# A change to a kernel

A Trainium2 kernel in raw Bass. Each change is traced through the code before it is run; then its result is given, and at the end why.

## The inputs

From the reference program:

~~~python
kernel_name = 'mk_metaformer_d1_conv_nchw128_r2_27ddea'
_drawn_inputs = setup_inputs
def setup_inputs(seed: int=0):
    np.random.seed(seed)
    _w = jnp.asarray
    def _rec_inputs():
        import jax
        import jax.numpy as jnp
        _gk = jax.random.key(seed)
        x = -7.109e-05 + 0.9999 * jax.random.normal(jax.random.fold_in(_gk, 1), (8, 64, 128, 128), jnp.float32)
        return x
    x = _rec_inputs()
    def _L0_conv_setup():
        import jax, jax.numpy as jnp
        import numpy as np
        C = 64
        GROUPS = 8
        EPS = 1e-05
        key = jax.random.key(seed)
        ks = jax.random.split(key, 7)
        x = jax.random.normal(ks[0], (8, C, 128, 128), dtype=jnp.float32)
        gn_w = jax.random.normal(ks[1], (C,), dtype=jnp.float32) * 0.02 + 1.0
        gn_b = jax.random.normal(ks[2], (C,), dtype=jnp.float32) * 0.02
        w1 = jax.random.normal(ks[3], (C, C), dtype=jnp.float32) * (1.0 / np.sqrt(C))
        b1 = jax.random.normal(ks[4], (C,), dtype=jnp.float32) * 0.02
        w2 = jax.random.normal(ks[5], (C, C), dtype=jnp.float32) * (1.0 / np.sqrt(C))
        b2 = jax.random.normal(ks[6], (C,), dtype=jnp.float32) * 0.02
        return {'x': x, 'gn_w': gn_w, 'gn_b': gn_b, 'w1': w1, 'b1': b1, 'w2': w2, 'b2': b2}
    _L0_conv_all = _L0_conv_setup()
    _L0_conv_in = {k: v for k, v in _L0_conv_all.items() if k in ('gn_w', 'gn_b', 'w1', 'b1', 'w2', 'b2')}
    del _L0_conv_all
    def _L0_ffn_setup():
        import jax, jax.numpy as jnp
        import numpy as np
        B, S, D, E, H, O, K = (256, 1024, 64, 32, 256, 64, 8)
        key = jax.random.key(seed)
        k0, k1, k2, k3 = jax.random.split(key, 4)
        x = jax.random.normal(k0, (B, S, D), dtype=jnp.float32)
        gate_w = jax.random.normal(k1, (E, D), dtype=jnp.float32) * (1.0 / np.sqrt(D))
        gate_b = jnp.zeros((E,), dtype=jnp.float32)
        weight1 = jax.random.uniform(k2, (E, D + 1, H), dtype=jnp.float32, minval=-1.0, maxval=1.0) * (1.0 / np.sqrt(D + 1))
        weight2 = jax.random.uniform(k3, (E, H + 1, O), dtype=jnp.float32, minval=-1.0, maxval=1.0) * (1.0 / np.sqrt(H + 1))
        return {'x': x, 'gate_w': gate_w, 'gate_b': gate_b, 'weight1': weight1, 'weight2': weight2}
    _L0_ffn_all = _L0_ffn_setup()
    _L0_ffn_in = {k: v for k, v in _L0_ffn_all.items() if k in ('gate_w', 'gate_b', 'weight1', 'weight2')}
    del _L0_ffn_all
    return {'x': x, 'L0_conv_gn_w': _L0_conv_in['gn_w'], 'L0_conv_gn_b': _L0_conv_in['gn_b'], 'L0_conv_w1': _L0_conv_in['w1'], 'L0_conv_b1': _L0_conv_in['b1'], 'L0_conv_w2': _L0_conv_in['w2'], 'L0_conv_b2': _L0_conv_in['b2'], 'L0_ffn_gate_w': _L0_ffn_in['gate_w'], 'L0_ffn_gate_b': _L0_ffn_in['gate_b'], 'L0_ffn_weight1': _L0_ffn_in['weight1'], 'L0_ffn_weight2': _L0_ffn_in['weight2']}
def setup_inputs(seed=0):
    import zlib
    import numpy as np
    out = dict(_drawn_inputs(seed))
    spreads = {'L0_ffn_gate_b': (0.0, 0.8)}
    factors = {'L0_conv_gn_w': 7.238,
     'L0_conv_gn_b': 8.0,
     'L0_conv_b1': 21.524,
     'L0_conv_b2': 5.331,
     'L0_ffn_gate_w': 8.0,
     'L0_ffn_weight1': 8.0,
     'L0_ffn_weight2': 8.0}
    for name, (base, spread) in spreads.items():
        noise = np.random.default_rng([zlib.crc32(name.encode()), seed]).standard_normal(out[name].shape)
        drawn = base * np.exp(spread * noise) if base else spread * noise
        out[name] = jnp.asarray(drawn.astype(out[name].dtype))
    for name, factor in factors.items():
        out[name] = (out[name] * factor).astype(out[name].dtype)
    return out
~~~

## The kernel

This version passes the check below. Parts that the changes do not touch are left out, as marked.

~~~python
from contextlib import ExitStack
import concourse.bass as bass
from concourse import mybir
F32 = mybir.dt.float32
F32R = mybir.dt.float32r
U32 = mybir.dt.uint32
ALU = mybir.AluOpType
ACT = mybir.ActivationFunctionType
AX = mybir.AxisListType
P = 128
C = 64
HALVES = 2
NB = 8
PIX = 128 * 128
HW = PIX // HALVES
CH = 512
SUB = 256
NCH = HW // CH
GRP = 4
NG = NCH // GRP
NE = 32
K = 8
HID = 256
EPS_C = 1e-6
EPS = 1e-5
GN_GROUP = 8
GATHERS = K * NE // P
SHARED = 5
ORDER = (0, 5, 1, 6, 2, 7, 3, 4)
PIECES = 4
PIECE = HW // 2 // PIECES
CAND = PIECES * K
MRG = 2 * CAND + PIECES
STEPS = NCH + 1
L_AT = {1: (0, 1), 2: (2, 3), 3: (4, 5), 8: (6, 7)}
C_AT = {s: tuple(range(GRP * (s - 4), GRP * (s - 3))) for s in range(4, 8)}
S_AT = {9: (0, 1), 10: (2, 3, 4, 5), 11: (6, 7, 8, 9), 12: (10, 11, 12, 13), 13: (14, 15)}
ADD_AT = {10: (0, 1), 11: (2, 3), 12: (4, 5), 13: (6, 7), 14: (8,), 15: (9,), 16: (10, 11)}
LATE_ADD_AT = {0: 12, 1: 13, 2: 14, 3: 15}
MAX_AT, FIND_AT, EXP_AT = {1: 0, 4: 1, 6: 2, 8: 3}, {2: 0, 5: 1, 7: 2, 10: 3}, {3: 0, 6: 1, 8: 2, 11: 3}
SUMX_AT = {0: (0, 1), 1: (2,), 2: (3,)}
PAIR_AT, NORM_AT = (10, 12, 14), (8, 9, 10)
MEAN_AT, RSTD_AT, GN_AT, MERGE_AT = 3, 8, 13, 11
NL, NSPREAD = 2 * PIECES, 2 * NCH
def spreads(s, p1, tl):
    def of(t):
        return ([("L", k) for k in L_AT.get(t, ())] if tl else []) + \
               ([("C", k) for k in C_AT.get(t, ())] + [("S", k) for k in S_AT.get(t, ())] if p1 else [])
    return of(s), sum(len(of(t)) for t in range(s))
def spread_pairs(it):
    if isinstance(it, int):
        return ((it + 1) * NSPREAD if it < 1 else
                2 * NSPREAD + (NL + NSPREAD) * min(it - 1, 6) + NL * max(it - 7, 0)) // 2
    return NSPREAD + (NL + NSPREAD) // 2 * (it - 1)
def chunk_of(s):
    return GRP * (s % GRP) + s // GRP
def spread_at(it, kind, k, p1, tl):
    every = [job for s in range(STEPS) for job in spreads(s, p1, tl)[0]]
    i = every.index((kind, k))
    return i % 2, spread_pairs(it) + i // 2 + 1
def mk_metaformer_kernel(nc, x, gn_w, gn_b, w1T, b1, w2T, b2, gateT, gate_b, e_w1, e_w2, *outs):
    ctx = ExitStack()
    with ctx:
        def sb(name, shape, dt=F32):
            return ctx.enter_context(nc.sbuf_tensor(name, shape, dt))
        def bank(name):
            return ctx.enter_context(nc.psum_tensor(name, [P, CH], F32))
        def sem(name):
            return ctx.enter_context(nc.semaphore(name))
        xs = [sb(f"xs{i}", [P, HW]) for i in range(2)]
        us = [sb(f"us{i}", [P, HW]) for i in range(2)]
        lg = [sb(f"lg{i}", [P, HW // 2]) for i in range(2)]
# ... lines 73 to 77 left out
        ident = sb("ident", [P, P])
        stat_w = sb("stat_w", [P, 8, 32])
        spread = sb("spread", [P, 16 * 64], F32R)
        second = sb("second", [P, 1])
        gsel = sb("gsel", [P, P])
# ... lines 83 to 100 left out
        lnv, y0, ta, tb = (sb(n, [P, SUB]) for n in ("lnv", "y0", "ta", "tb"))
# ... lines 102 to 133 left out
        def batches(ap):
            return ap.rearrange("p (b g c) -> p b g c", b=NB, g=GATHERS)
# ... lines 136 to 139 left out
        ew1 = us[0][0:C + 1, :].rearrange("d (e n) -> d e n", e=NE)
        ew2 = xs[0][:, 0:NE * 2 * C].rearrange("p (e k o) -> p e k o", e=NE, k=2)
        eb2 = gbd[0:NE, :]
# ... lines 143 to 161 left out
        w_in, x_in = sem("w_in"), [sem(f"x_in{m}") for m in range(NG)]
        const_p, const_v, const_d, const_t = sem("const_p"), sem("const_v"), sem("const_d"), sem("const_t")
        sumx_done, mean_ready, mean_steps = sem("sumx_done"), sem("mean_ready"), sem("mean_steps")
# ... lines 165 to 172 left out
        sqx_done, grp_done = sem("sqx_done"), sem("grp_done")
# ... lines 174 to 184 left out
        ew_in, l1_done, gelu_done, l2_done = (sem(n) for n in ("ew_in", "l1_done", "gelu_done", "l2_done"))
        eo_ready, ob_done, diag_ready = (sem(n) for n in ("eo_ready", "ob_done", "diag_ready"))
        pxr_done, eq_ready, z_done, add_done, row_ready = (
            sem(n) for n in ("pxr_done", "eq_ready", "z_done", "add_done", "row_ready"))
        pex_done, ebias_ready = sem("pex_done"), sem("ebias_ready")
        pool_steps, const_steps = sem("pool_steps"), sem("const_steps")
        x_h = x.rearrange("b c (h m q n) -> b h c m q n", h=HALVES, m=GRP, q=NG)
        out_ts = [o.rearrange("b (h j p t) c -> b j p h (t c)", h=HALVES, j=NCH, p=P) for o in outs]
        out_rows = [o.rearrange("b p c -> (b p) c") for o in outs]
        def tensor_of(b):
            return max(b - SHARED + 1, 0)
        MEAN_STEPS, RSTD_STEPS, GN_STEPS, TAIL_STEPS = 1, 4, 7, 46
        CONST_P, CONST_V = 1, 1
        def chunk(buf, s):
            j = chunk_of(s)
            return buf[:, CH * j:CH * (j + 1)]
        def piece(buf, i):
            return buf[:, PIECE * i:PIECE * (i + 1)]
        def used(eng, it, kind, k, p1, tl):
            bank, count = spread_at(it, kind, k, p1, tl)
            eng.wait_ge(bc_used[bank], count)
        def first(jobs):
            return len(jobs) // 2 if len(jobs) >= 4 else 0
        def wait(eng, s, value):
            if not isinstance(value, int) or value > 0:
                eng.wait_ge(s, value)
        def hold(eng, cell):
            eng.tensor_tensor(cell, second[:, 0:1], second[:, 0:1], ALU.mult)
        class Steps:
            def __init__(self, eng, s, base):
                self.eng, self.sem, self.base, self.n = eng, s, base, 0
            def __call__(self, ins):
                self.n += 1
                ins.then_inc(self.sem, 1)
                self.eng.wait_ge(self.sem, self.base + self.n)
        def newton(link, v, y, a, eps):
            link(nc.vector.scalar_tensor_tensor(out=a, in0=v, scalar=eps, in1=y, op0=ALU.add, op1=ALU.mult))
            link(nc.vector.scalar_tensor_tensor(out=a, in0=a, scalar=-0.5, in1=y, op0=ALU.mult, op1=ALU.mult))
        block = ctx.enter_context(nc.Block())
        @block.sync
        def _(sp):
            def load(b, m, slot):
                for h in range(HALVES):
                    dst = xs[slot][C * h:C * h + C, :].rearrange("c (k q n) -> c k q n", k=GRP, q=NG)[:, :, m, :]
                    src = x_h[b, h, :, :, m, :] if isinstance(b, int) else \
                        x_h[bass.ds(b, 1), h, :, :, m, :].rearrange("a c m n -> (a c) m n")
                    sp.dma_start(dst, src).then_inc(x_in[m], 16)
            for m in range(NG):
                load(0, m, 0)
            for vec, src in enumerate((gn_w, gn_b, b1, b2)):
                for h in range(HALVES):
                    sp.dma_start(vecs[C * h:C * h + C, vec:vec + 1], src.rearrange("(c a) -> c a", a=1)).then_inc(w_in, 16)
            sp.dma_start(gate_bias[:], gate_b.rearrange("(e a) -> e a", a=1)).then_inc(w_in, 16)
            sp.wait_ge(const_d, 1)
            for h in range(HALVES):
                r = slice(C * h, C * h + C)
                sp.dma_start(w1bd[r, r], w1T).then_inc(w_in, 16)
                sp.dma_start(w2bd[r, r], w2T).then_inc(w_in, 16)
                sp.dma_start(gbd[r, NE * h:NE * h + NE], gateT).then_inc(w_in, 16)
            for m in range(NG):
                load(1, m, 1)
            def iteration(it, par, loads):
                for s in range(NCH + 1):
                    if s < NCH:
                        sp.wait_ge(tok_done, it * NCH + s + 1)
                        if isinstance(it, int):
                            q = tensor_of(it)
                            dst = out_ts[q][it if q == 0 else 0, chunk_of(s)]
                        else:
                            dst = out_ts[0][bass.ds(it, 1), chunk_of(s)].rearrange("a p h n -> (a p) h n")
                        sp.dma_start(dst, tok[s % 2][:].rearrange("p h t c -> p h (t c)")).then_inc(stored[s % 2], 16)
                    if loads and (s > GRP and s % GRP == 1 or s == NCH):
                        m = NG - 1 if s == NCH else s // GRP - 1
                        sp.wait_ge(grp_done, it * NG + m + 1)
                        load(it + 2, m, par)
            iteration(0, 0, True)
            with sp.Fori(0, 2) as i:
                iteration(2 * i + 1, 1, True)
                iteration(2 * i + 2, 0, True)
            iteration(5, 1, True)
            iteration(6, 0, False)
            sp.wait_ge(grp_done, 7 * NG)
            sp.dma_start(ew1, e_w1.rearrange("e d n -> d e n")).then_inc(ew_in, 16)
            for k in range(2):
                sp.dma_start(ew2[:, :, k, :], e_w2[:, k * P:(k + 1) * P, :].rearrange("e p o -> p e o")).then_inc(ew_in, 16)
            sp.dma_start(eb2, e_w2[:, HID, :]).then_inc(ew_in, 16)
            iteration(7, 1, False)
        @block.tensor
        def _(pe):
            def sub_sum(dst, src, s, sub, start):
                c, q = s % GRP, 2 * (s // GRP) + sub
                col = CH * chunk_of(s) if src.shape[-1] == HW else CH * (s % GRP)
                return pe.matmul(dst[32 * c:32 * c + 32], stat_w[:, q, :], src[:, col + SUB * sub:col + SUB * sub + SUB],
                                 start=start, stop=True, skip_group_check=True)
            def sum_group(dst, src, m, first):
                for sub in range(2):
                    for c in range(GRP):
                        mm = sub_sum(dst, src, GRP * m + c, sub, first and m == 0 and sub == 0)
                return mm
            def spread_chunk(dst, stat, j):
                c = j // GRP
                for sub in range(2):
                    w = 2 * C * (2 * (j % GRP) + sub)
                    mm = pe.matmul(dst[:, SUB * sub:SUB * sub + SUB], spread[32 * c:32 * c + 32, w:w + 2 * C],
                                   stat[32 * c:32 * c + 32, :], start=True, stop=True)
                return mm
            def iteration(it, par, p1, p2, tl):
                b, n, t = it, it + 1, it - 1
                nxt = 1 - par
                def spread_stat(job, i, s):
                    kind, k = job
                    if kind == "L" and k == 0:
                        pe.wait_ge(rstd2_ready, t + 1)
                    if kind == "C" and k == 0:
                        pe.wait_ge(mean_ready, n + 1)
                    if kind == "S" and k == 0:
                        pe.wait_ge(rstd_ready, n + 1)
                    wait(pe, bc_used[i % 2], spread_pairs(it) + i // 2)
                    if kind == "L":
                        for h in range(2):
                            j = 2 * k + h
                            c, w = j // GRP, 4 * C * (j % GRP)
                            mm = pe.matmul(bc[i % 2][:, SUB * h:SUB * h + SUB], spread[32 * c:32 * c + 32, w:w + 4 * C:2],
                                           rstd2_s[32 * c:32 * c + 32, :], start=True, stop=True)
                    else:
                        mm = spread_chunk(bc[i % 2], mean_s if kind == "C" else rstd_s, chunk_of(k))
                    mm.then_inc(bc_filled[i % 2], 1)
                def conv1(b, par, s):
                    if s == 0:
                        pe.wait_ge(w1n_ready, 2 * (b + 1))
                    wait(pe, h_done, NCH * b + s)
                    pe.matmul(pc[:], w1n[par][:], chunk(us[par], s), start=True, stop=True).then_inc(c_done, 1)
                def conv2(s):
                    pe.wait_ge(h_done, NCH * b + s + 1)
                    wait(pe, x1_done, NCH * b + s)
                    pe.matmul(pd[:], w2bd[:], hid[s % 2][:], start=True, stop=True).then_inc(d_done, 1)
                def logits_and_tokens(s):
                    pe.wait_ge(x1_done, NCH * b + s + 1)
                    wait(pe, lcopy_done, NCH * b + s)
                    col = CH * chunk_of(s)
                    for slot in range(2):
                        mm = pe.matmul(lgp[C * slot:C * slot + C], gcen[:],
                                       xs[par][:, col + SUB * slot:col + SUB * slot + SUB], start=True, stop=True)
                    mm.then_inc(e_done, 1)
                    wait(pe, tok_done, NCH * b + s)
                    for k in range(4):
                        mm = pe.transpose(pt[:, P * k:P * k + P], xs[par][:, col + k:col + CH:4], ident[:])
                    mm.then_inc(t_done, 1)
                for s in range(STEPS):
                    jobs, before = spreads(s, p1, tl)
                    jobs = [(job, before + i, s) for i, job in enumerate(jobs)]
                    if p2 and s + 1 < NCH:
                        conv1(b, par, s + 1)
                    if p1 and s == GN_AT + 2:
                        pe.wait_ge(gnred_ready, 2 * (n + 1))
                        pe.matmul(gn_p, gsel[:], gs[:], start=True, stop=True).then_inc(gnps_done, 1)
                    if tl and s == MERGE_AT + 1:
                        pe.wait_ge(top_ready, PIECES * (t + 1))
                        pe.wait_ge(expl_done, PIECES * (t + 1))
                        if p1:
                            pe.wait_ge(rstd_ready, n + 1)
                        for r in range(4):
                            mm = pe.matmul(mrg_p[:, MRG * r:MRG * r + MRG], ident[:, NE * r:NE * r + NE], cnd[:],
                                           start=True, stop=True)
                        mm.then_inc(mrg_done, 1)
                    for job in jobs[:first(jobs)]:
                        spread_stat(*job)
                    if p2 and s >= 1:
                        logits_and_tokens(s - 1)
                    if p2 and not p1 and s in PAIR_AT:
                        spread_pixels(PAIR_AT.index(s))
                    if not p1 and not p2 and s == 4:
                        pe.wait_ge(ew_in, 64)
                        pe.wait_ge(tok_done, NCH * NB)
                        for par in range(2):
                            mm = pe.matmul(pt[C * par:C * par + C, 0:NE], eb2, ident[0:NE, 0:NE], start=True, stop=True)
                        mm.then_inc(pex_done, 1)
                        pe.wait_ge(z_ready, 1)
                        pe.wait_ge(h_done, NCH * NB)
                        pool_rows(0, 6)
                    if p2 and s < NCH:
                        conv2(s)
# ... lines 367 to 384 left out
                    if p2 and (s > GRP and s % GRP == 1 or s == NCH):
                        m = NG - 1 if s == NCH else s // GRP - 1
                        pe.wait_ge(sqx_done, NCH * b + GRP * (m + 1))
                        sum_group(st2[:, SUB:2 * SUB], sqx[:].rearrange("p g n -> p (g n)"), m, False).then_inc(grp_done, 1)
                    if p1 and s in SUMX_AT:
                        if s == 0:
# ... lines 391 to 396 left out
                        if m == NG - 1:
                            mm.then_inc(sumx_done, 1)
            def pool_rows(b0, b1):
                for b in range(b0, b1):
                    for g in range(GATHERS):
                        mm = pe.matmul(pc[0:C, NE * b:NE * b + NE], zs[:, b, g, :], esel[:],
                                       start=(g == 0), stop=(g == GATHERS - 1))
                mm.then_inc(pool_done, 1)
            def spread_pixels(p):
                pe.wait_ge(diag_ready, p + 1)
                wait(pe, eq_ready, p - 1)
                pe.matmul(bc[p % 2][:], ones[:], diags[p], start=True, stop=True).then_inc(pxr_done, 1)
            pe.wait_ge(const_v, CONST_V)
            pe.wait_ge(w_in, 16 * 15)
            pe.matmul(pe_b[:, 0:C], cen[:], gbd[:], start=True, stop=True).then_inc(const_t, 1)
            pe.wait_ge(const_v, CONST_V + 1)
            iteration(-1, 1, True, False, False)
            iteration(0, 0, True, True, False)
            with pe.Fori(0, 3) as i:
                iteration(2 * i + 1, 1, True, True, True)
                iteration(2 * i + 2, 0, True, True, True)
            iteration(7, 1, False, True, True)
            iteration(8, 0, False, False, True)
            spread_pixels(3)
            pe.wait_ge(z_ready, 2)
            pool_rows(6, NB)
# ... lines 423 to 460 left out
        def _(act):
            def rsqrt_start(v, ln, y, eps, ln_done, y_ready, count):
                nc.scalar.activation(ln, v, ACT.Ln, bias=eps).then_inc(ln_done, 1)
                act.wait_ge(ln_done, count)
                nc.scalar.activation(y, ln, ACT.Exp, scale=-0.5).then_inc(y_ready, 1)
            def token_rsqrt(part, b0, b1):
                act.wait_ge(rvar_ready, part + 1)
                n = slice(GATHERS * b0, GATHERS * b1)
                rsqrt_start(tr[:, 1, n], tr[:, 3, n], tr[:, 2, n], 0.0, rln_done, ry_ready, part + 1)
            def iteration(it, par, p1, p2, tl):
                b, n, t = it, it + 1, it - 1
                nxt = 1 - par
                def relu(b, par, s):
                    act.wait_ge(c_done, NCH * b + s + 1)
                    wait(act, d_done, NCH * b + s - 1)
                    if s == 0:
                        act.wait_ge(w1n_ready, 2 * (b + 1))
                    nc.scalar.activation(hid[s % 2][:], pc[:], ACT.Relu, bias=b1n[:, par:par + 1]).then_inc(h_done, 1)
                def square_xc(k):
                    used(act, it, "C", k, p1, tl)
                    wait(act, sumsq_done, NG * n + k // GRP)
                    nc.scalar.activation(sqc[:, k % GRP, :], chunk(us[nxt], k), ACT.Square).then_inc(sqc_done, 1)
                def square_u(k):
                    used(act, it, "S", k, p1, tl)
                    wait(act, usq_done, NCH * n + k - 1)
                    if k == 0:
                        wait(act, gnred_ready, 2 * n)
                    nc.scalar.activation(junk[:, k % 2, :], chunk(us[nxt], k), ACT.Square,
                                         accum_out=gsq[:, k:k + 1]).then_inc(usq_done, 1)
                for s in range(STEPS):
                    def squares(at, late):
                        ks = C_AT.get(at, S_AT.get(at, ())) if p1 else ()
                        for k in ks[len(ks) // 2:] if late else ks[:len(ks) // 2]:
                            (square_xc if at in C_AT else square_u)(k)
# ... lines 495 to 497 left out
                    if p2 and s >= 1:
                        act.wait_ge(e_done, NCH * b + s)
                        j = chunk_of(s - 1)
                        nc.scalar.activation(lg[par][:, SUB * j:SUB * (j + 1)], lgp, ACT.Copy).then_inc(lcopy_done, 1)
                        act.wait_ge(t_done, NCH * b + s)
                        wait(act, stored[(s - 1) % 2], 16 * (8 * b + (s - 1) // 2))
                        nc.scalar.activation(tok[(s - 1) % 2][:].rearrange("p h t c -> p t h c"),
                                             pt[:].rearrange("p (t h c) -> p t h c", t=4, h=2), ACT.Copy).then_inc(tok_done, 1)
                    squares(s, False)
                    if tl and s == 0:
                        act.wait_ge(grp_done, NG * (t + 1))
                        nc.scalar.activation(ta[:], st2[:, 0:SUB], ACT.Square).then_inc(msq_done, 1)
                        act.wait_ge(var2_ready, t + 1)
                        rsqrt_start(v2[:], ta[:], y2[:], 0.0, ln2_done, y2_ready, t + 1)
                    if p1 and s == RSTD_AT:
                        act.wait_ge(sumsq_done, NG * (n + 1))
                        act.wait_ge(const_v, CONST_V)
                        nc.scalar.activation(lnv[:], st1[:, SUB:2 * SUB], ACT.Ln, bias=gt[:, 10:11]).then_inc(lnv_done, 1)
                        act.wait_ge(lnv_done, n + 1)
                        nc.scalar.activation(y0[:], lnv[:], ACT.Exp, scale=-0.5).then_inc(y0_ready, 1)
                    if tl and s in EXP_AT:
                        i = EXP_AT[s]
                        act.wait_ge(top_ready, PIECES * t + i + 1)
                        nc.scalar.activation(piece(lg[nxt], i), piece(lg[nxt], i), ACT.Exp, bias=nmax[:, i:i + 1],
                                             accum_out=cnd[:, 2 * CAND + i:2 * CAND + i + 1]).then_inc(expl_done, 1)
                    if p2 and not p1 and s == NORM_AT[1]:
                        token_rsqrt(0, 0, 6)
                    if tl and s == MERGE_AT + 2:
                        act.wait_ge(bias_ready, t + 1)
                        nc.scalar.activation(tval[:], fval[:], ACT.Exp, bias=gbm[:, 1:2]).then_inc(tval_done, 1)
                        nc.scalar.activation(dexp[:], cval[:, 0:4 * CAND:K], ACT.Exp, bias=gbm[:, 1:2]).then_inc(tval_done, 1)
                    if p1 and s == GN_AT + 2:
                        act.wait_ge(gnv_ready, n + 1)
                        rsqrt_start(gt[:, 3:4], gt[:, 8:9], gt[:, 4:5], 0.0, gnln_done, gny_ready, n + 1)
                    if p1 and s == NCH:
# ... lines 533 to 543 left out
            for i in range(4):
                act.wait_ge(l1_done, i + 1)
                nc.scalar.activation(hg[:, CH * i:CH * i + CH], h_banks[i][:], ACT.Gelu).then_inc(gelu_done, 1)
        @block.vector
        def _(dve):
            def iteration(it, par, p1, p2, tl):
                b, n, t = it, it + 1, it - 1
                nxt = 1 - par
                tail = Steps(dve, tail_steps, TAIL_STEPS * t if tl else 0)
                def pix(i):
                    return cnd[:, CAND + K * i:CAND + K * (i + 1)]
                def use_spread(job, i):
# ... lines 556 to 565 left out
                    else:
                        ins = nc.vector.tensor_tensor_reduce(chunk(us[nxt], k), chunk(us[nxt], k), stat, 1.0, 0.0,
                                                             ALU.mult, ALU.add, gsum[:, k:k + 1])
                    ins.then_inc(bc_used[i % 2], 1)
                for s in range(STEPS):
                    jobs, before = spreads(s, p1, tl)
                    jobs = [(job, before + i) for i, job in enumerate(jobs)]
                    if p1 and s == MEAN_AT:
                        link = Steps(dve, mean_steps, MEAN_STEPS * n)
                        dve.wait_ge(sumx_done, n + 1)
                        link(nc.vector.tensor_copy(hi[:], st1[:, 0:SUB]))
                        nc.vector.scalar_tensor_tensor(out=mean_s[:], in0=hi[:].bitcast(F32), scalar=second[:], in1=st1[:, 0:SUB],
                                                       op0=ALU.mult, op1=ALU.add).then_inc(mean_ready, 1)
                    if p1 and s == RSTD_AT + 1:
                        link = Steps(dve, rstd_steps, RSTD_STEPS * n)
# ... lines 581 to 584 left out
                        nc.vector.scalar_tensor_tensor(out=rstd_s[:], in0=hi[:].bitcast(F32), scalar=second[:], in1=tb[:],
                                                       op0=ALU.mult, op1=ALU.add).then_inc(rstd_ready, 1)
                    if p1 and s == GN_AT + 2:
                        link = Steps(dve, gn_steps, GN_STEPS * n)
# ... lines 589 to 648 left out
                    def pixels(half):
                        ks = slice(K // 2 * half, K // 2 * (half + 1))
                        onehot = onehots[p1]
                        shape = [NE, K // 2, 4 * CAND]
                        tail(nc.vector.tensor_tensor(onehot, iota[:].unsqueeze(1).broadcast_to(shape),
                                                     fposf[:, ks].unsqueeze(2).broadcast_to(shape), ALU.is_equal))
                        tail(nc.vector.tensor_tensor(onehot, onehot, cpix[:].unsqueeze(1).broadcast_to(shape), ALU.mult))
                        tail(nc.vector.tensor_reduce(pv[:, ks], onehot, AX.X, ALU.add))
# ... lines 657 to 695 left out
                    if tl and s == GN_AT + 2:
                        nc.vector.tensor_scalar(pv[:, K:2 * K], tval[:], gbm[:, 3:4], None, ALU.mult).then_inc(pv_ready, 1)
                    if p1 and s == GN_AT + 3:
                        if tl:
# ... lines 700 to 702 left out
                    if tl and s == STEPS - 1:
# ... lines 704 to 712 left out
                        tail(nc.vector.tensor_copy(tv_all[:, at, :], pvt[:, GATHERS:].unsqueeze(1)))
                        nc.vector.tensor_scalar(offs[:], offs[:], float(PIX), None, ALU.add).then_inc(idx_ready, 1)
                        assert tail.n == TAIL_STEPS, tail.n
            lns = Steps(dve, ln_steps, 0)
            def token_norm(part, b0, b1, stages=(0, 1, 2)):
                n0, n1 = GATHERS * b0, GATHERS * b1
                shape = [P, n1 - n0, C]
# ... lines 720 to 723 left out
                if 0 in stages:
                    dve.wait_ge(rows_in[part], 16 * GATHERS * (b1 - b0))
                    lns(nc.vector.tensor_reduce(mean, r, AX.X, ALU.add))
                    lns(nc.vector.tensor_scalar(mean, mean, 1.0 / C, None, ALU.mult))
                    lns(nc.vector.tensor_tensor(zz, r, mean.unsqueeze(2).broadcast_to(shape), ALU.subtract))
                if 1 in stages:
                    lns(nc.vector.tensor_tensor(q, zz, zz, ALU.mult))
                    lns(nc.vector.tensor_reduce(var, q, AX.X, ALU.add))
                    nc.vector.tensor_scalar(var, var, 1.0 / C, EPS, ALU.mult, ALU.add).then_inc(rvar_ready, 1)
                if 2 in stages:
                    dve.wait_ge(ry_ready, part + 1)
                    newton(lns, var, y, a, 0.0)
                    lns(nc.vector.scalar_tensor_tensor(out=rs, in0=a, scalar=1.5, in1=y, op0=ALU.add, op1=ALU.mult))
                    lns(nc.vector.tensor_tensor(ws, rs, tv_all[:, b0:b1].rearrange("p b g -> p (b g)"), ALU.mult))
                    nc.vector.tensor_tensor(zz, zz, ws.unsqueeze(2).broadcast_to(shape), ALU.mult).then_inc(z_ready, 1)
            def diagonals(p):
                pairs = px_all[:, 2 * p:2 * p + 2, :].rearrange("p b g -> p (b g)")
                shape = [P, 2 * GATHERS, P]
                nc.vector.tensor_tensor(diags[p].rearrange("p (n i) -> p n i", i=P), ident[:].unsqueeze(1).broadcast_to(shape),
                                        pairs.unsqueeze(2).broadcast_to(shape), ALU.mult).then_inc(diag_ready, 1)
            def equal_pixels(p):
                dve.wait_ge(pxr_done, p + 1)
                for i, b in enumerate((2 * p, 2 * p + 1)):
                    for f in range(GATHERS):
                        ins = nc.vector.tensor_scalar(eq[:, b, f, :], bc[p % 2][:, SUB * i:SUB * i + SUB],
                                                      px_all[:, b, f:f + 1], None, ALU.is_equal)
                ins.then_inc(eq_ready, 1)
                dve.wait_ge(eq_ready, p + 1)
            cv = Steps(dve, const_steps, 0)
# ... lines 753 to 756 left out
            for r in range(4):
                nc.vector.memset(rowoff[32 * r:32 * r + 32, :], float(SUB * (r // 2) + HW * (r % 2)))
            nc.vector.memset(offs[:], 0.0)
            nc.vector.memset(gt[:, 10:11], EPS_C)
            cv(nc.vector.memset(stat_w[:], 0.0))
            sw = stat_w[:].rearrange("p q m -> p (q m)")
            for h in range(HALVES):
                for d in range(2):
                    ins = nc.vector.memset(sw[C * h:C * h + C, h + 16 * d:h + 16 * d + 34 * 7 + 1:34], 1.0 / C)
            cv(ins)
            dve.wait_ge(const_p, CONST_P)
            nc.vector.tensor_copy(spread[:], lg[0][:, 0:1024])
            nc.vector.tensor_copy(rep[:].rearrange("e (k f) -> e k f", k=4),
                                  ident[0:NE, 0:NE].unsqueeze(1).broadcast_to([NE, 4, NE]))
            nc.vector.tensor_reduce(kmask[:], ident[:].rearrange("p (k e) -> p k e", k=4), AX.X, ALU.add)
            cv(nc.vector.tensor_reduce(esel[:], ident[:].rearrange("p (k e) -> p e k", k=4), AX.X, ALU.add))
            cv(nc.vector.memset(cen[:], 0.0))
            for h in range(HALVES):
                ins = nc.vector.memset(cen[C * h:C * h + C, C * h:C * h + C], 1.0 / C)
            cv(ins)
            nc.vector.tensor_tensor(cen[:], ident[:], cen[:], ALU.subtract).then_inc(const_v, 1)
            dve.wait_ge(w_in, 16 * 15)
            dve.wait_ge(const_t, 1)
            nc.vector.tensor_copy(gcen[:], pe_b[:, 0:C]).then_inc(const_v, 1)
            dve.wait_ge(const_v, CONST_V + 1)
            iteration(-1, 1, True, False, False)
            iteration(0, 0, True, True, False)
            with dve.Fori(0, 3) as i:
                iteration(2 * i + 1, 1, True, True, True)
                iteration(2 * i + 2, 0, True, True, True)
            iteration(7, 1, False, True, True)
            iteration(8, 0, False, False, True)
            diagonals(3)
            token_norm(1, 6, NB)
            dve.wait_ge(pool_done, 2)
# ... lines 792 to 799 left out
            for par in range(2):
                rows, shape = slice(C * par, C * par + C), [C, 4, NE // 2, NB]
                ins = nc.vector.tensor_tensor(
                    eot[rows].rearrange("o (b k e) -> o k e b", b=NB, k=4)[:, :, par:NE:2, :],
                    eb2t[rows, par:NE:2].unsqueeze(1).unsqueeze(3).broadcast_to(shape),
                    pd[rows, 0:NE // 2 * NB].rearrange("o (e b) -> o e b", b=NB).unsqueeze(1).broadcast_to(shape), ALU.add)
            ins.then_inc(eo_ready, 1)
            def contributions(i):
                b = ORDER[i]
                dve.wait_ge(ob_done, i + 1)
                shape = [P, GATHERS, C]
                nc.vector.tensor_tensor(zc[:, b], pe_b[:, C * b:C * b + C].unsqueeze(1).broadcast_to(shape),
                                        tv_all[:, b].unsqueeze(2).broadcast_to(shape), ALU.mult).then_inc(z_done, 1)
            dve.wait_ge(ob_done, NB)
            for i in range(NB):
                contributions(i)
            for i, b in enumerate(ORDER):
                dve.wait_ge(add_done, i + 1)
                rv = rows_all[:, b].rearrange("p g c -> p (g c)")
                col = GATHERS * C * (i // 2)
                nc.vector.tensor_tensor(rv, rv, add_banks[i % 2][:, col:col + GATHERS * C], ALU.add).then_inc(row_ready, 1)
        @block.gpsimd
        def _(pool):
            cp = Steps(pool, pool_steps, 0)
            nc.gpsimd.memset(ident[:], 0.0)
            nc.gpsimd.memset(gsel[:], 1.0 / (GN_GROUP * PIX))
            nc.gpsimd.memset(lg[0][:, 0:1024], 0.0)
            nc.gpsimd.memset(second[:], -1.0)
            nc.gpsimd.iota(iota[:], pattern=[[1, 4 * CAND]], base=0, channel_multiplier=0, allow_small_or_imprecise_dtypes=True)
            cp(nc.gpsimd.memset(lg[1][:, 0:1], 0.0))
            cp(nc.gpsimd.affine_select(out=ident[:], in_=ident[:], compare_op=ALU.not_equal, fill=1.0, base=0,
                                       pattern=[[-1, P]], channel_multiplier=1))
            for q in range(4):
                for copy in range(2):
                    v = lg[0][32 * q:32 * q + 32, 0:1024].rearrange("p (r y) -> p r y", r=16)
                    cp(nc.gpsimd.affine_select(out=v, in_=v, compare_op=ALU.not_equal, fill=1.0, base=-16 * copy,
                                               pattern=[[-1, 16], [0, C]], channel_multiplier=1))
                v = second[32 * q:32 * q + 32, :]
                cp(nc.gpsimd.affine_select(out=v, in_=v, compare_op=ALU.is_ge, fill=0.0, base=-16,
                                           pattern=[[0, 1]], channel_multiplier=1))
            for h in range(HALVES):
                v = gsel[C * h:C * h + C, :].rearrange("p (a g i) -> p a g i", a=2, g=C // GN_GROUP)
                pat = [[0, 2], [-GN_GROUP, C // GN_GROUP], [0, GN_GROUP]]
                cp(nc.gpsimd.affine_select(out=v, in_=v, compare_op=ALU.is_ge, fill=0.0, base=0, pattern=pat,
                                           channel_multiplier=1))
                pat = [[0, 2], [GN_GROUP, C // GN_GROUP], [0, GN_GROUP]]
                cp(nc.gpsimd.affine_select(out=v, in_=v, compare_op=ALU.is_ge, fill=0.0, base=GN_GROUP - 1, pattern=pat,
                                           channel_multiplier=-1))
            nc.gpsimd.memset(lg[1][:, 0:1], 0.0).then_inc(const_p, 1)
            def gather(b):
                last = max(b, SHARED - 1)
                for q in range(2):
                    pool.wait_ge(stored[q], 16 * (NCH // 2) * (last + 1))
                pool.wait_ge(idx_ready, last + 1)
                pool.wait_ge(late_ready, 1)
                for g in range(GATHERS):
                    nc.gpsimd.indirect_dma_start(
                        rows_all[:, b, g, :], None, out_rows[tensor_of(b)],
                        bass.IndirectOffsetOnAxis(ap=idx_all[:, b, g:g + 1], axis=0)).then_inc(rows_in[b >= 6], 16)
            def iteration(it, par, p1, p2, tl):
                b, n, t = it, it + 1, it - 1
                nxt = 1 - par
                for s in range(STEPS):
                    if p2 and not p1 and 1 <= s <= 6:
                        gather(s - 1)
                    if p2 and s in LATE_ADD_AT:
                        k = LATE_ADD_AT[s]
                        pool.wait_ge(w1n_ready, 2 * (b + 1))
                        nc.gpsimd.tensor_tensor(chunk(xs[par], k), chunk(xs[par], k), chunk(us[par], k),
                                                ALU.add).then_inc(s_done, 1)
                    if p2 and s < NCH:
                        pool.wait_ge(x1_done, NCH * b + s + 1)
                        wait(pool, grp_done, NG * b + s // GRP)
                        xc = chunk(xs[par], s)
                        nc.gpsimd.tensor_tensor(sqx[:, s % GRP, :], xc, xc, ALU.mult).then_inc(sqx_done, 1)
                    if p1:
                        for k in ADD_AT.get(s, ()):
                            used(pool, it, "S", k, p1, tl)
                            nc.gpsimd.tensor_tensor(chunk(xs[nxt], k), chunk(xs[nxt], k), chunk(us[nxt], k),
                                                    ALU.add).then_inc(s_done, 1)
            iteration(-1, 1, True, False, False)
            iteration(0, 0, True, True, False)
            with pool.Fori(0, 3) as i:
                iteration(2 * i + 1, 1, True, True, True)
                iteration(2 * i + 2, 0, True, True, True)
            iteration(7, 1, False, True, True)
            iteration(8, 0, False, False, True)
            gather(6)
            gather(7)
            before = [0] * len(outs)
            for i, b in enumerate(ORDER):
                pool.wait_ge(row_ready, i + 1)
                q = tensor_of(b)
                for g in range(GATHERS):
                    wait(pool, scattered[q], 16 * before[q])
                    nc.gpsimd.indirect_dma_start(
                        out_rows[q], bass.IndirectOffsetOnAxis(ap=idx_all[:, b, g:g + 1], axis=0),
                        rows_all[:, b, g, :], None).then_inc(scattered[q], 16)
                    before[q] += 1
            for q in range(len(outs)):
                pool.wait_ge(scattered[q], 16 * before[q])
def kernel(x, L0_conv_gn_w, L0_conv_gn_b, L0_conv_w1, L0_conv_b1, L0_conv_w2, L0_conv_b2,
           L0_ffn_gate_w, L0_ffn_gate_b, L0_ffn_weight1, L0_ffn_weight2):
# ... lines 903 to 905 left out
    ins = {
        "x": np.ascontiguousarray(x).reshape(NB, C, PIX),
        "gn_w": L0_conv_gn_w, "gn_b": L0_conv_gn_b,
        "w1T": np.asarray(L0_conv_w1).T, "b1": L0_conv_b1,
        "w2T": np.asarray(L0_conv_w2).T, "b2": L0_conv_b2,
        "gateT": np.asarray(L0_ffn_gate_w).T, "gate_b": L0_ffn_gate_b,
# ... lines 912 to 915 left out
    for name, a in ins.items():
        a = np.ascontiguousarray(a)
        arrays[f"in_{name}"] = a
        args.append(nc.dram_tensor(f"in_{name}", a.shape, mybir.dt.from_np(a.dtype), kind="ExternalInput").ap())
    names = []
    for i, count in enumerate([SHARED] + [1] * (NB - SHARED)):
        names.append(f"out_rows{i}")
        args.append(nc.dram_tensor(names[-1], (count, PIX, C), F32, kind="ExternalOutput").ap())
# ... lines 924 to 928 left out
~~~

## The check

Each version is built for the chip and then run in the instruction-level simulator with its race detector on. The run must end, and the outputs must be finite and agree with the reference within bounds. A version can fail by a data race, a semaphore race, a deadlock, NaN or inf, wrong values, a read of memory that it has not written, or a refusal by the build. The simulator fills memory that was never written with NaN and refuses most reads of bytes that still belong to an earlier tile.

## Change 1, to the kernel above

~~~diff
--- before.py
+++ after.py
@@ -194,7 +194,6 @@
         def tensor_of(b):
             return max(b - SHARED + 1, 0)
         MEAN_STEPS, RSTD_STEPS, GN_STEPS, TAIL_STEPS = 1, 4, 7, 46
-        CONST_P, CONST_V = 1, 1
         def chunk(buf, s):
             j = chunk_of(s)
             return buf[:, CH * j:CH * (j + 1)]
@@ -243,8 +242,18 @@
                 sp.dma_start(gbd[r, NE * h:NE * h + NE], gateT).then_inc(w_in, 16)
             for m in range(NG):
                 load(1, m, 1)
+            def load_weights(part):
+                e = slice(NE // 4 * part, NE // 4 * (part + 1))
+                if part == 0:
+                    sp.wait_ge(grp_done, 7 * NG)
+                    sp.dma_start(eb2, e_w2[:, HID, :]).then_inc(ew_in, 16)
+                sp.dma_start(ew1[:, e], e_w1[e].rearrange("e d n -> d e n")).then_inc(ew_in, 16)
+                for k in range(2):
+                    sp.dma_start(ew2[:, e, k, :], e_w2[e, k * P:(k + 1) * P, :].rearrange("e p o -> p e o")).then_inc(ew_in, 16)
             def iteration(it, par, loads):
                 for s in range(NCH + 1):
+                    if isinstance(it, int) and it == NB - 1 and s in (2, 5, 8, 11):
+                        load_weights((s - 2) // 3)
                     if s < NCH:
                         sp.wait_ge(tok_done, it * NCH + s + 1)
                         if isinstance(it, int):
@@ -263,11 +272,6 @@
                 iteration(2 * i + 2, 0, True)
             iteration(5, 1, True)
             iteration(6, 0, False)
-            sp.wait_ge(grp_done, 7 * NG)
-            sp.dma_start(ew1, e_w1.rearrange("e d n -> d e n")).then_inc(ew_in, 16)
-            for k in range(2):
-                sp.dma_start(ew2[:, :, k, :], e_w2[:, k * P:(k + 1) * P, :].rearrange("e p o -> p e o")).then_inc(ew_in, 16)
-            sp.dma_start(eb2, e_w2[:, HID, :]).then_inc(ew_in, 16)
             iteration(7, 1, False)
         @block.tensor
         def _(pe):
@@ -297,6 +301,8 @@
                         pe.wait_ge(rstd2_ready, t + 1)
                     if kind == "C" and k == 0:
                         pe.wait_ge(mean_ready, n + 1)
+                        if not p2:
+                            pe.wait_ge(const_v, 2)
                     if kind == "S" and k == 0:
                         pe.wait_ge(rstd_ready, n + 1)
                     wait(pe, bc_used[i % 2], spread_pairs(it) + i // 2)
@@ -337,6 +343,9 @@
                         conv1(b, par, s + 1)
                     if p1 and s == GN_AT + 2:
                         pe.wait_ge(gnred_ready, 2 * (n + 1))
+                        if not p2:
+                            pe.wait_ge(const_p, 2)
+                            pe.wait_ge(w_in, 16 * 15)
                         pe.matmul(gn_p, gsel[:], gs[:], start=True, stop=True).then_inc(gnps_done, 1)
                     if tl and s == MERGE_AT + 1:
                         pe.wait_ge(top_ready, PIECES * (t + 1))
@@ -354,7 +363,7 @@
                     if p2 and not p1 and s in PAIR_AT:
                         spread_pixels(PAIR_AT.index(s))
                     if not p1 and not p2 and s == 4:
-                        pe.wait_ge(ew_in, 64)
+                        pe.wait_ge(ew_in, 16 * 13)
                         pe.wait_ge(tok_done, NCH * NB)
                         for par in range(2):
                             mm = pe.matmul(pt[C * par:C * par + C, 0:NE], eb2, ident[0:NE, 0:NE], start=True, stop=True)
@@ -406,11 +415,11 @@
                 pe.wait_ge(diag_ready, p + 1)
                 wait(pe, eq_ready, p - 1)
                 pe.matmul(bc[p % 2][:], ones[:], diags[p], start=True, stop=True).then_inc(pxr_done, 1)
-            pe.wait_ge(const_v, CONST_V)
+            pe.wait_ge(const_v, 1)
+            iteration(-1, 1, True, False, False)
             pe.wait_ge(w_in, 16 * 15)
             pe.matmul(pe_b[:, 0:C], cen[:], gbd[:], start=True, stop=True).then_inc(const_t, 1)
-            pe.wait_ge(const_v, CONST_V + 1)
-            iteration(-1, 1, True, False, False)
+            pe.wait_ge(const_v, 3)
             iteration(0, 0, True, True, False)
             with pe.Fori(0, 3) as i:
                 iteration(2 * i + 1, 1, True, True, True)
@@ -511,7 +520,7 @@
                         rsqrt_start(v2[:], ta[:], y2[:], 0.0, ln2_done, y2_ready, t + 1)
                     if p1 and s == RSTD_AT:
                         act.wait_ge(sumsq_done, NG * (n + 1))
-                        act.wait_ge(const_v, CONST_V)
+                        act.wait_ge(const_v, 2)
                         nc.scalar.activation(lnv[:], st1[:, SUB:2 * SUB], ACT.Ln, bias=gt[:, 10:11]).then_inc(lnv_done, 1)
                         act.wait_ge(lnv_done, n + 1)
                         nc.scalar.activation(y0[:], lnv[:], ACT.Exp, scale=-0.5).then_inc(y0_ready, 1)
@@ -763,9 +772,15 @@
             for h in range(HALVES):
                 for d in range(2):
                     ins = nc.vector.memset(sw[C * h:C * h + C, h + 16 * d:h + 16 * d + 34 * 7 + 1:34], 1.0 / C)
-            cv(ins)
-            dve.wait_ge(const_p, CONST_P)
-            nc.vector.tensor_copy(spread[:], lg[0][:, 0:1024])
+            ins.then_inc(const_v, 1)
+            dve.wait_ge(const_p, 1)
+            for q in range(4):
+                r = slice(32 * q, 32 * q + 32)
+                lo, up = (ident[r, 32 * q + 16 * i:32 * q + 16 * (i + 1)] for i in range(2))
+                nc.vector.tensor_tensor(tb[r, 0:16], lo, up, ALU.add)
+                cv(nc.vector.tensor_reduce(tb[r, 16:17], up, AX.X, ALU.add))
+            nc.vector.tensor_copy(spread[:].rearrange("p (r y) -> p r y", y=C), tb[:, 0:16].unsqueeze(2).broadcast_to([P, 16, C]))
+            nc.vector.tensor_scalar(second[:], tb[:, 16:17], -1.0, None, ALU.mult)
             nc.vector.tensor_copy(rep[:].rearrange("e (k f) -> e k f", k=4),
                                   ident[0:NE, 0:NE].unsqueeze(1).broadcast_to([NE, 4, NE]))
             nc.vector.tensor_reduce(kmask[:], ident[:].rearrange("p (k e) -> p k e", k=4), AX.X, ALU.add)
@@ -775,11 +790,10 @@
                 ins = nc.vector.memset(cen[C * h:C * h + C, C * h:C * h + C], 1.0 / C)
             cv(ins)
             nc.vector.tensor_tensor(cen[:], ident[:], cen[:], ALU.subtract).then_inc(const_v, 1)
-            dve.wait_ge(w_in, 16 * 15)
+            dve.wait_ge(const_v, 2)
+            iteration(-1, 1, True, False, False)
             dve.wait_ge(const_t, 1)
             nc.vector.tensor_copy(gcen[:], pe_b[:, 0:C]).then_inc(const_v, 1)
-            dve.wait_ge(const_v, CONST_V + 1)
-            iteration(-1, 1, True, False, False)
             iteration(0, 0, True, True, False)
             with dve.Fori(0, 3) as i:
                 iteration(2 * i + 1, 1, True, True, True)
@@ -821,31 +835,20 @@
         @block.gpsimd
         def _(pool):
             cp = Steps(pool, pool_steps, 0)
-            nc.gpsimd.memset(ident[:], 0.0)
-            nc.gpsimd.memset(gsel[:], 1.0 / (GN_GROUP * PIX))
-            nc.gpsimd.memset(lg[0][:, 0:1024], 0.0)
-            nc.gpsimd.memset(second[:], -1.0)
+            cp(nc.gpsimd.memset(ident[:], 0.0))
+            nc.gpsimd.affine_select(out=ident[:], in_=ident[:], compare_op=ALU.not_equal, fill=1.0, base=0,
+                                    pattern=[[-1, P]], channel_multiplier=1).then_inc(const_p, 1)
             nc.gpsimd.iota(iota[:], pattern=[[1, 4 * CAND]], base=0, channel_multiplier=0, allow_small_or_imprecise_dtypes=True)
-            cp(nc.gpsimd.memset(lg[1][:, 0:1], 0.0))
-            cp(nc.gpsimd.affine_select(out=ident[:], in_=ident[:], compare_op=ALU.not_equal, fill=1.0, base=0,
-                                       pattern=[[-1, P]], channel_multiplier=1))
-            for q in range(4):
-                for copy in range(2):
-                    v = lg[0][32 * q:32 * q + 32, 0:1024].rearrange("p (r y) -> p r y", r=16)
-                    cp(nc.gpsimd.affine_select(out=v, in_=v, compare_op=ALU.not_equal, fill=1.0, base=-16 * copy,
-                                               pattern=[[-1, 16], [0, C]], channel_multiplier=1))
-                v = second[32 * q:32 * q + 32, :]
-                cp(nc.gpsimd.affine_select(out=v, in_=v, compare_op=ALU.is_ge, fill=0.0, base=-16,
-                                           pattern=[[0, 1]], channel_multiplier=1))
+            cp(nc.gpsimd.memset(gsel[:], 1.0 / (GN_GROUP * PIX)))
             for h in range(HALVES):
                 v = gsel[C * h:C * h + C, :].rearrange("p (a g i) -> p a g i", a=2, g=C // GN_GROUP)
                 pat = [[0, 2], [-GN_GROUP, C // GN_GROUP], [0, GN_GROUP]]
                 cp(nc.gpsimd.affine_select(out=v, in_=v, compare_op=ALU.is_ge, fill=0.0, base=0, pattern=pat,
                                            channel_multiplier=1))
                 pat = [[0, 2], [GN_GROUP, C // GN_GROUP], [0, GN_GROUP]]
-                cp(nc.gpsimd.affine_select(out=v, in_=v, compare_op=ALU.is_ge, fill=0.0, base=GN_GROUP - 1, pattern=pat,
-                                           channel_multiplier=-1))
-            nc.gpsimd.memset(lg[1][:, 0:1], 0.0).then_inc(const_p, 1)
+                ins = nc.gpsimd.affine_select(out=v, in_=v, compare_op=ALU.is_ge, fill=0.0, base=GN_GROUP - 1, pattern=pat,
+                                              channel_multiplier=-1)
+            ins.then_inc(const_p, 1)
             def gather(b):
                 last = max(b, SHARED - 1)
                 for q in range(2):
~~~

### Trace

1. Hunks in order.
   - `CONST_P, CONST_V` are deleted.
   - SP: `load_weights(part)` moves the expert loads into `iteration(7, ...)` at s = 2, 5, 8, 11. It writes `ew1` (us[0]), `ew2` (xs[0]) and `eb2` (gbd) and increments `ew_in`.
   - PE: "C" job 0 waits `const_v` 2 when `not p2`. The `gsel` matmul waits `const_p` 2 and `w_in` 240. `ew_in` is waited to 208. `iteration(-1)` moves ahead of the `pe_b` matmul, and `const_v` 3 follows.
   - ACT: `const_v` 2 before the `gt[:, 10:11]` read.
   - DVE: `const_v` 1 on the `stat_w` memset. `spread` and `second` are derived from `ident` through `tb`. `iteration(-1)` moves ahead of `gcen`. The `w_in` wait goes.
   - Pool: `lg` and `second` writes go, `const_p` 1 follows `ident`, `const_p` 2 follows `gsel`.

2. `ew_in` count. Part 0 issues `eb2` (1) plus 3; parts 1 to 3 issue 3 each, so 1 + 12 = 13 DMAs and 208. `pe.wait_ge(ew_in, 16 * 13)` is the full total, so no partial set of DMAs meets it. This matters because the Trainium skill's DMA page says an intermediate count does not show which bytes landed. Slices: part 3 gives e = 24..31; `ew1[:, e]` is [65, 8, 256] and the source after `e d n -> d e n` is [65, 8, 256]. `ew2[:, e, k, :]` is [128, 8, 64], and so is its source. The shapes match.

3. Can the loads overwrite live data? The wait is still `grp_done >= 28`, made at s = 2 of iteration 7. PE's 28th increment is at s = 16 of iteration 6, after the last `logits_and_tokens(15)` reads of xs[0]. The old code made the same wait earlier in SP order, so each DMA now starts no sooner. Parts 1 to 3 follow on SP, which has already waited. SP blocking at s = 2 delays only the stores of batch 7, and `grp_done` 28 depends on iteration 6 only, whose stores were issued already. No cycle appears. `eb2` overwrites `gbd`, whose reader is the `pe_b` matmul before iteration 0; `grp_done` 28 is a later PE increment.

4. `const_v` values. DVE increments are: stat_w memset to 1, `cen` subtraction to 2, `gcen` copy to 3. All are on DVE in order, so each threshold has one meaning. PE's first wait of 1 covers `stat_w`: the four strided memsets precede or carry the increment on a strict-FIFO engine, and the zero memset before them was waited by `cv`. The SUMX matmuls at s = 0..2 need only `stat_w` and x.

5. Does PE read `spread` before it is written? In iteration -1, `tl` is False, so jobs begin with ("C", 0) at s = 4. That job waits `mean_ready` 1, then `const_v` 2 because p2 is False. The `spread` copy precedes the `cen` increment on DVE, with several `cv` waits between. The read is ordered.

6. Are the new constants right? For partition 32q + i, `lo` holds the identity at i < 16 and `up` at i >= 16. Their sum is one at column i mod 16, for example i = 3 gives column 3 and i = 19 gives column 3. The old selects put 1 at r = i and r = i - 16, broadcast over 64; the new copy broadcasts [P, 16] over y = 64 into 1024 columns. Same bytes. `second` was -1 for i >= 16 and 0 below; reducing `up` gives 1 or 0, times -1 gives the same (up to -0.0, which is harmless in a multiply-add).

7. Legality and ordering of these DVE instructions. `lo` and `up` both start at partition 32q, the same quadrant, so the two-quadrant hang in the Trainium skill's VectorE page does not apply. `tb` is SBUF, [P, 256]. The skill warns that DVE read-after-write without a semaphore is stale: each `cv(tensor_reduce)` waits, after an in-order add, so after q = 3 all of `tb[:, 0:17]` has landed before the two consumers. `second` is read in the mean step as a pointer scalar; `dve.wait_ge(const_v, 2)` stands before that. `ident` is read after `const_p` 1.

8. Pool. `cp(memset ident)` waits, then the in-place select increments `const_p`. `cp(memset gsel)` waits before the selects. For h = 0 the second select is not waited, but h = 1's first touches partitions 64..127, so no bytes meet. The final select increments to 2; every core must respond for completion, and each core runs its queue in order, so h = 0's work is also done. The PE waits `const_p` 2 before `gsel`. `iota` precedes it on Pool; DVE's `pixels` is reached only in tl iterations, after PE's `gn_p` chain.

9. Removed DVE wait `w_in` 240: are `vecs` and `w1bd` still covered in iteration -1? PE waits `w_in` 240 at s = 15 before the gn matmul and its `gnps_done`. The GN lines consuming that are left out (iteration), so their exact first read of `vecs` is unseen; weights folded after the group statistics would inherit the order through `gnps_done`. The count is right: 8 + 1 + 6 = 15 DMAs. Iteration 0's own use follows `const_t`, which also follows `w_in`.

10. Cycle among PE and DVE? PE finishes iteration -1, issues `pe_b`, then waits `const_v` 3. DVE finishes iteration -1, waits `const_t`, copies, increments to 3. PE's iteration -1 needs DVE's iteration -1 steps only, and ACT's `const_v` 2 is earlier. `const_d` for SP comes from DVE's set-up, so `w_in` can complete. No circle.

11. PSUM: the `pe_b` matmul now comes after iteration -1, where it could meet an engine still reading a tensor in that bank. `gn_p` is the candidate, and its allocation is left out. `pe_b` is read by DVE after its iteration and PE waits `const_v` 3 before iteration 0's `lgp` writes, so the new pair itself is closed; the unseen alias stays a residual risk.

12. Removed `lg` memsets: the printed readers of `lg` follow ACT's logit copies, and the old `spread` source is replaced. `second` has no printed Pool reader.

13. Forecast: a pass. The riskiest new access is PE's `spread` read at s = 4 of iteration -1, closed by `pe.wait_ge(const_v, 2)`. Residual risk is a data race in the unseen GN lines or an alias of `pe_b`.

Verdict before the run: it passes the check (chance of passing: 82 in 100).

### Result

The version failed with a semaphore race.

~~~text
SemaphoreRace: SP (I-76) increments semaphore 101:x_in0 from 32 to 48 and is not ordered after PE (I-639)'s wait for it >= 32, which can be met by SP (I-52) (incremented it to 16), SP (I-53) (incremented it to 32) and also by SP (I-53) (incremented it to 32) and this update: on hardware the wait may pass after either.
~~~

## Trying a fix

SP's `load(0, 0, 0)` makes two DMAs (I-52, I-53) that raise `x_in0` to 16 and 32; `load(1, 0, 1)` starts with I-76, which raises it to 48. Between them SP waits only for `const_d`. PE's wait for 32 (I-639, likely among the left-out SUMX lines) is meant for the first two, but part of I-76's increments may stand in for missing ones of I-52. Before the change PE waited for `w_in` 240 ahead of `iteration(-1, ...)`; those DMAs were issued after batch 0's loads, which likely settled the count. Moving `iteration(-1, ...)` ahead of that wait exposed the race. It is enough here that the increment to 48 follows those to 32. Waiting on SP before each second load supplies this for all four `x_in` semaphores and keeps PE's early start.

~~~diff
--- before.py
+++ after.py
@@ -242,4 +242,5 @@
                 sp.dma_start(gbd[r, NE * h:NE * h + NE], gateT).then_inc(w_in, 16)
             for m in range(NG):
+                sp.wait_ge(x_in[m], 32)
                 load(1, m, 1)
             def load_weights(part):
~~~

Each `load(0, m, 0)` contributes exactly two increments of 16, so SP's wait for 32 is met by them alone, and `load(1, m, 1)` is issued only afterwards. PE's wait for 32 then has no alternative source. No deadlock arises, since the awaited DMAs are already issued and need nothing from another engine. Remaining risk lies in the left-out GN lines, which lost DVE's direct `w_in` wait, and in a possible PSUM alias of `pe_b`. Chance of passing: 83 in 100.

The patched version failed with a data race.

~~~text
RaceCondition: Serialization hazard (Pool instruction with Q7 core 0 reading SBUF partitions 64-79 then Pool instruction with Q7 core 4 reading SBUF partitions 64-79): the earlier instruction is Pool instruction #13 and engine Pool is only synchronized with Pool instructions through #12 when the current instruction issues; two Q7 cores both reading, or both writing, the same 16 SBUF partitions at the same time can corrupt data and hang the Pool engine (seen on trn2 hardware). Make the Pool engine wait for the earlier instruction's completion before it issues the current one.
Earlier instruction:
[cut]
~~~

### A second try, on top of the first

The semaphore race is gone, so the first repair held; a Pool hazard it hid now shows. Cores are counted from an operand's start partition. The `gsel` select with h = 1 starts at partition 64, so core 0 reads 64-79; a 128-partition instruction reads those with core 4. The next printed Pool instruction is the `tensor_tensor` add on `xs[nxt]` at s = 10 of `iteration(-1, ...)`, likely the current one; the message is cut before naming either. Change 1 took `cp` off the last select and made it increment `const_p`, which Pool never awaits; the old `cp` waited for it. The h = 0 second select needs no wait: h = 1 uses other partitions. Pool needs a wait for `const_p` 2 before leaving the set-up, covering every later instruction.

~~~diff
--- before.py
+++ after.py
@@ -851,4 +851,5 @@
                                               channel_multiplier=-1)
             ins.then_inc(const_p, 1)
+            pool.wait_ge(const_p, 2)
             def gather(b):
                 last = max(b, SHARED - 1)
~~~

`const_p` gets one increment from the `ident` select and one from the last `gsel` select, so 2 is its final value and only Pool's own issued work is awaited: no deadlock and no early pass. The core 0 and core 4 accesses to partitions 64-79 are then apart. The earlier full-width `gsel` memset is already awaited by `cp`. What remains is the left-out GN code and `pe_b`'s placement. Chance of passing: 84 in 100.

The patched version passed the check.

The run confirms both hunks together, in the simulator and not on a chip; the first hunk was also run without the second, and the semaphore race did not return. The patch cures both faults. Each group of batch 1 is now issued only after the same group of batch 0 has landed; Pool now stops until `gsel` is built. Wrapping the last select in `cp`, with `const_p` raised otherwise, would also mend the second fault. Which PE wait and which later Pool instruction meet the faults rests on left-out lines or a cut message.

## Why change 1 failed

For a wait for at least a count, an uncounted increment is safe when ordered after the wait, or after the increments the wait counted. That decides the first fault. The likely protection before was the strong order of completion increments on the Trainium skill's DMA page: every `w_in` DMA spans 32 or 64 partitions (k = 16), so the full 240 implies that batch 0 landed.

A chip could be harmed. The same page says that two DMAs in flight on one semaphore can fill each other's count before the earlier one has landed, so sums may read stale `xs[0]` (not run).

The second fault has its own rule: two Q7 cores may not both read, or both write, the same 16 partitions at the same time, so an earlier Pool instruction whose start partition puts another core on them must be awaited. That hazard too is real on trn2.

The trace in hindsight. Step 4 went wrong at "The SUMX matmuls at s = 0..2 need only `stat_w` and x". It took x as guarded by its semaphore and never counted `x_in`, which `load` raises for batch 0 and again for batch 1.

Step 9 counted the 15 DMAs behind the removed DVE wait on `w_in`, but asked only about `vecs` and `w1bd`; no step asked what else the moved PE wait had ordered. Later loads show the contrast: `sp.wait_ge(grp_done, it * NG + m + 1)` precedes `load(it + 2, m, par)`.

Step 8 compared bytes within the set-up and let `const_p` serve PE. It did not ask which core takes partitions 64-79 in the next Pool instruction, once the last select had lost its `cp`.

Step 10 also says that `const_d` comes from DVE's set-up; the line that increments it is not printed. Step 13's residual risks were data races in the GN lines or an alias of `pe_b`, neither of these faults.

To carry over. When a wait is moved later, recount every semaphore whose DMAs sit earlier on the same issuing queue. If a later DMA raises the same semaphore, something must order that DMA after the consumer's earlier wait or after the increments which that wait counts, as the patch does, or make sure that the earlier DMAs have landed before that wait. When a Pool instruction that starts at another partition loses its wait, check which cores the Pool instructions up to the next wait that covers it put on the same partitions.
